# A change to a kernel

A Trainium2 kernel in raw Bass. Each change is traced through the code before it is run; then its result is given, and at the end why.

## The inputs

From the reference program:

~~~python
kernel_name = 'mk_conv_preact_d1_conv_nhwc32_7d4a07'
~~~

The reference program's inputs, by name, type and shape:

~~~text
x: float32 [128, 224, 32, 32]
L0_conv_Wq: float32 [224, 224]
L0_conv_Wk: float32 [224, 224]
L0_conv_Wv: float32 [224, 224]
L0_conv_Wo: float32 [224, 224]
L0_conv_bo: float32 [224]
L0_conv_pos_emb: float32 [1, 1, 8, 16, 16]
L0_conv_scale: float32 [1]
~~~

## The kernel

This version passes the check below. Lines that stand in the diff are not repeated here, as marked.

~~~python
from contextlib import ExitStack
import concourse.bass as bass
from concourse import mybir
from concourse.alu_op_type import AluOpType as ALU
ACT = mybir.ActivationFunctionType
AX = mybir.AxisListType
F32 = mybir.dt.float32
F32R = mybir.dt.float32r
I32 = mybir.dt.int32
F16 = mybir.dt.float16
B, C, HH, WW = 128, 224, 32, 32
WS = 8
NW = HH // WS
TOK = HH * WW
CH, CP = 2, C // 2
HEADS = 8
D = C // HEADS
DP = 32
HG = 2
HPG = HEADS // HG
WIN = NW * NW
PAIRS = 4
TILE = 128
T2 = 2
STEPS = B * TOK // (T2 * TILE)
HALVES = STEPS // 2
HTOK = TOK // 2
G = 16
GROUP_N = C * HH * (WW // G)
EPS = 1e-5
MASK = -1e30
X_SCALE = 16.0
# ... lines 33 to 41 stand in the diff
LOOP_AT = 4
ROUNDS = (STEPS - LOAD_LEAD - LOOP_AT) // PERIOD
LOOP_END = LOOP_AT + ROUNDS * PERIOD
LAST = STEPS + STORE_LAG - 2
def build(nc, x, wq, wk, wv, wo, bo, pos, scale, out):
    ctx = ExitStack()
    with ctx:
        def sb(name, shape, dt=F32):
            return ctx.enter_context(nc.sbuf_tensor(name, shape, dt))
        def sem(name):
            return ctx.enter_context(nc.semaphore(name))
        x_sb = sb("x_sb", [CP, XBUFS, CH, TOK])
        sq = sb("sq", [CP, CH, TOK])
        part = sb("part", [CP, CH, 2 * G])
        st = sb("st", [CP, 2 * G])
        var = sb("var", [CP, G])
        mean_w = sb("mean_w", [CP, WW])
        guess = sb("guess", [CP, G], I32)
        rstd = sb("rstd", [CP, G])
        half_var = sb("half_var", [CP, G])
        three_halves = sb("three_halves", [CP, G])
        newton = sb("newton", [CP, G])
        rstd_t = sb("rstd_t", [CP, TILE])
        xc = sb("xc", [CP, CH, HTOK])
        xn = sb("xn", [CP, CH, HTOK])
        xhi = sb("xhi", [CP, 2, CH, HTOK], F16)
        xlo = sb("xlo", [CP, 2, CH, HTOK], F16)
        q_cut = sb("q_cut", [128, HG, 2, HTOK], F16)
# ... lines 70 to 81 stand in the diff
        wqk_f = sb("wqk_f", [CP, CH, 2 * 256])
        wqk = sb("wqk", [CP, 2, CH, 2 * 256], F16)
        wv_f = sb("wv_f", [CP, CH, C])
        wv_s = sb("wv_s", [CP, 2, CH, C], F16)
        wo_f = sb("wo_f", [128, HG, C])
        wo_s = sb("wo_s", [128, 2, HG, C], F32R)
        bo_sb = sb("bo_sb", [CP, CH])
        scale_sb = sb("scale_sb", [128, 1])
        w_max = sb("w_max", [128, 3])
        w_top = sb("w_top", [128, 3])
        w_pow = sb("w_pow", [128, 3], I32)
        alpha = sb("alpha", [128, 3], I32)
        unscale = sb("unscale", [128, 3])
        s_scale = sb("s_scale", [128, 1])
        pos_f = sb("pos_f", [128, HG, 32])
# ... lines 97 to 116 stand in the diff
        w_scaled = sem("w_scaled")
        w_hi = sem("w_hi")
        w_lo = sem("w_lo")
        summed_x = sem("summed_x")
        squared = sem("squared")
        totals = sem("totals")
        stats = sem("stats")
        refined = sem("refined")
        rstd_ready = sem("rstd_ready")
        centred = sem("centred")
        normed = sem("normed")
        x_hi = sem("x_hi")
        x_lo = sem("x_lo")
# ... lines 130 to 142 stand in the diff
        exped = sem("exped")
# ... lines 144 to 150 stand in the diff
        o_kept = sem("o_kept")
        o_hi = sem("o_hi")
        o_lo = sem("o_lo")
        projected = sem("projected")
        final = sem("final")
        STAT_OPS = 8
        NEWTON = 3
        ROOT_OPS = 4 * NEWTON
        def wait(eng, s, n, i, per_round):
            if isinstance(i, int):
                if n > 0:
                    eng.wait_ge(s, n)
            else:
                assert n > 0
                eng.wait_ge(s, n + i * per_round)
        def rounds(eng, step):
            for t in range(FIRST, LOOP_AT):
                step(t, 0)
            with eng.Fori(0, ROUNDS) as i:
                for t in range(LOOP_AT, LOOP_AT + PERIOD):
                    step(t, i)
            for t in range(LOOP_END, LAST + 1):
                step(t, 0)
        def per_step(eng, s, g, i, each=1):
            wait(eng, s, each * (g + 1), i, each * PERIOD)
        def per_half(eng, s, h, i, each=1):
            wait(eng, s, each * (h + 1), i, each * PERIOD // 2)
        def per_image(eng, s, b, i, each=1):
            wait(eng, s, each * (b + 1), i, each * PERIOD // 4)
        def image_at(t, lead):
            b, r = divmod(t + lead, 4)
            return b if r == 0 and 0 <= b < B else None
        def half_at(t, lead):
            h, r = divmod(t + lead, 2)
            return h if r == 0 and 0 <= h < HALVES else None
        def is_step(g):
# ... lines 187 to 192 stand in the diff
                engine.tensor_tensor(
                    xc[:, ch, :].rearrange("p (r nh w) -> p nh r w", nh=NW, w=WW),
                    x_sb[:, b % XBUFS, ch].rearrange("p (nh r w) -> p nh r w", nh=NW, r=WS)[:, :, hh * 4:hh * 4 + 4, :],
                    mean_w[:, :].unsqueeze(1).unsqueeze(1).broadcast_to((CP, NW, WS // 2, WW)),
                    ALU.subtract).then_inc(centred, 1)
        block = ctx.enter_context(nc.Block())
        @block.sync
        def _(sp):
            sp.wait_ge(zeroed, 8)
            n_w = 0
            def load_weights(dst, src):
                sp.dma_start(dst, src).then_inc(weights_loaded, 16)
            for kind, w in ((0, wq), (1, wk)):
                for ch in range(CH):
                    load_weights(wqk_f[:, ch, kind * 256:kind * 256 + 256].rearrange("p (h d) -> p h d", d=DP)[:, :, 0:D],
                                 w[ch * CP:(ch + 1) * CP, :].rearrange("p (h d) -> p h d", d=D))
                    n_w += 1
            for ch in range(CH):
                load_weights(wv_f[:, ch, :], wv[ch * CP:(ch + 1) * CP, :])
                n_w += 1
            for hg in range(HG):
                for h in range(HPG):
                    row = (hg * HPG + h) * D
                    load_weights(wo_f[h * DP:h * DP + D, hg, :], wo[row:row + D, :])
                    n_w += 1
                for h in range(HPG):
                    for a in range(2):
                        p0 = h * 32 + a * WIN
                        load_weights(pos_f[p0:p0 + WIN, hg, a * WIN:(a + 1) * WIN], pos[0, 0, hg * HPG + h])
                        n_w += 1
            sp.dma_start(bo_sb[:, :], bo.rearrange("(ch p) -> p ch", p=CP),
                         allow_slow_non_contiguous=True).then_inc(weights_loaded, 16)
            load_weights(scale_sb[:, :], scale.partition_broadcast(128))
            assert n_w + 2 == N_WEIGHTS
            def step(t, i):
                b = image_at(t, -STORE_LAG)
                if b is not None:
                    per_step(sp, final, 4 * b + 3, i, CH)
                    sp.dma_start(out[b + i * XBUFS].rearrange("(ch p) y z -> p ch (y z)", p=CP) if isinstance(i, int)
# ... lines 232 to 243 stand in the diff
                    sp.dma_start(x_sb[:, b % XBUFS],
# ... lines 245 to 250 stand in the diff
        @block.tensor
        def _(pe):
            def split_product(dst, w_parts, x_parts, chunks):
                n = 0
                for a, c in PASSES:
                    for ch in range(chunks):
                        last = nc.tensor.matmul(dst, w_parts(a, ch), x_parts(c, ch),
                                                start=(n == 0), stop=(n == 3 * chunks - 1))
                        n += 1
                return last
            x_parts = (xhi, xlo)
            o_parts = (ohi, olo)
            def project_qk(u, j, i):
                h, hg = divmod(u, 2)
# ... lines 265 to 366 stand in the diff
            rounds(pe, step)
# ... lines 368 to 392 stand in the diff
                h = half_at(t, SPLIT_LEAD)
                if h is not None:
                    per_half(act, normed, h, i)
                    per_half(act, qk_done, h - 2, i, 4)
                    per_step(act, v_done, 2 * (h - 2) + 1, i)
                    nc.scalar.activation(xhi[:, h % 2], xn[:, :, :], ACT.Copy).then_inc(x_hi, 1)
                b = image_at(t, SQ_LEAD)
                if b is not None:
                    wait(act, x_loaded[b % XBUFS], 16 * (b // XBUFS + 1), i, 16)
                    per_image(act, summed_x, b - 1, i, 2 * CH)
                    nc.scalar.activation(sq[:, 0, :], x_sb[:, b % XBUFS, 0], ACT.Square).then_inc(squared, 1)
                if is_step(t):
                    per_step(act, shifted, t, i)
                    nc.scalar.activation(sc[:, t % 2], sc[:, t % 2], ACT.Exp).then_inc(exped, 1)
# ... lines 407 to 416 stand in the diff
                if is_step(u):
                    keep_qk(u, 1, i)
                if is_step(t - 1):
# ... lines 420 to 434 stand in the diff
            nc.vector.memset(wqk_f[:, :, :], 0.0).then_inc(zeroed, 1)
            nc.vector.memset(x_scale[:, :], X_SCALE).then_inc(zeroed, 1)
            nc.vector.memset(wo_f[:, :, :], 0.0).then_inc(zeroed, 1)
            nc.vector.memset(pos_f[:, :, :], MASK).then_inc(zeroed, 1)
            nc.vector.memset(ones[:, :], 1.0).then_inc(zeroed, 1)
            nc.vector.memset(three_halves[:, :], 1.5).then_inc(zeroed, 1)
            nc.vector.memset(q_bd[:, :, :, :, :, :].rearrange("p a b c d e -> p (a b c d e)").bitcast(F32), 0.0).then_inc(zeroed, 1)
            nc.vector.memset(w_max[:, :], 0.0).then_inc(zeroed, 1)
            dve.wait_ge(zeroed, 8)
            dve.wait_ge(weights_loaded, 16 * N_WEIGHTS)
            for n, w in enumerate((wqk_f[:, :, 0:256], wqk_f[:, :, 256:512], wv_f[:, :, :])):
                nc.vector.tensor_reduce(w_max[0:CP, n:n + 1], w, AX.XY, ALU.max,
                                        apply_absolute_value=True).then_inc(w_absmax, 1)
            dve.wait_ge(w_allmax, 1)
            n_factor = 0
            def factor(ins):
                nonlocal n_factor
                n_factor += 1
                ins.then_inc(w_factor, 1)
                dve.wait_ge(w_factor, n_factor)
            exponent = 0x7F800000
            factor(nc.vector.tensor_scalar(w_top[:, :], w_top[:, :], 2.0 ** -100, None, ALU.max))
            factor(nc.vector.tensor_scalar(w_pow[:, :], w_top[:, :].bitcast(I32), exponent, None, ALU.bitwise_and))
            factor(nc.vector.tensor_scalar(alpha[:, :], w_pow[:, :], -1.0, float((254 - 1) << 23), ALU.mult, ALU.add))
            factor(nc.vector.tensor_scalar(unscale[:, :], w_pow[:, :].bitcast(F32), 0.125, None, ALU.mult))
            factor(nc.vector.tensor_tensor(s_scale[:, :], unscale[:, 0:1], unscale[:, 1:2], ALU.mult))
            factor(nc.vector.tensor_tensor(s_scale[:, :], s_scale[:, :], scale_sb[:, :], ALU.mult))
            factors = alpha[:, :].bitcast(F32)
            for n, (w, parts) in enumerate(((wqk_f[:, :, 0:256], CP), (wqk_f[:, :, 256:512], CP), (wv_f[:, :, :], CP))):
                nc.vector.tensor_scalar(w, w, factors[0:parts, n:n + 1], None, ALU.mult).then_inc(w_scaled, 1)
            nc.vector.tensor_scalar(wo_f[:, :, :], wo_f[:, :, :], unscale[:, 2:3], None, ALU.mult).then_inc(w_scaled, 1)
            dve.wait_ge(w_hi, 3)
            nc.vector.tensor_copy(pos_sb[:, :, :, :], pos_f[:, :, :].unsqueeze(2).broadcast_to((128, HG, PAIRS, 32))).then_inc(pos_ready, 1)
            dve.wait_ge(pos_ready, 1)
            for parts, full in ((wqk, wqk_f), (wv_s, wv_f), (wo_s, wo_f)):
                nc.vector.tensor_tensor(parts[:, 1], full[:, :, :], parts[:, 0], ALU.subtract).then_inc(w_lo, 1)
            def keep_qk(u, j, i):
                h, hg = divmod(u, 2)
# ... lines 473 to 482 stand in the diff
                make().then_inc(stats, 1)
# ... lines 484 to 490 stand in the diff
                yield lambda: nc.vector.tensor_tensor(var[:, :], var[:, :], msq, ALU.add)
                yield lambda: nc.vector.tensor_scalar(var[:, :], var[:, :], 0.0, EPS, ALU.max, ALU.add)
# ... lines 493 to 508 stand in the diff
                b = g // 4
                if ch == 0:
                    per_step(dve, projected, g, i)
# ... lines 512 to 518 stand in the diff
                if b is None:
                    return
                if ch == 0:
                    wait(dve, x_loaded[b % XBUFS], 16 * (b // XBUFS + 1), i, 16)
                    per_image(dve, totals, b - 1, i)
                nc.vector.tensor_reduce(part[:, ch, 0:G], x_sb[:, b % XBUFS, ch].rearrange(by_group, g=G, w=WW // G),
                                        AX.XY, ALU.add).then_inc(summed_x, 1)
            def group_squares(b, ch, i):
                if b is None:
                    return
                wait(dve, squared, CH * b + ch + 1, i, CH * XBUFS)
# ... lines 530 to 550 stand in the diff
                todo = []
                b_stat = image_at(t, STAT_LEAD)
                if b_stat is not None:
                    per_half(dve, centred, 2 * b_stat - 1, i, CH)
                    per_image(dve, rstd_ready, b_stat - 1, i)
                    todo = list(enumerate(stat_ops(b_stat, i)))
                def small():
                    if todo:
                        if todo[0][0] == 0:
                            per_image(dve, totals, b_stat, i)
                        stat_op(b_stat, i, *todo.pop(0))
                group_sums(image_at(t, RSQ_LEAD), 1, i)
                h = half_at(t, CENTRE_LEAD)
                if h is not None and h % 2 == 0:
                    per_image(dve, stats, h // 2, i, STAT_OPS)
                    per_half(dve, normed, h - 1, i)
                    centre(nc.vector, h, i)
                h = half_at(t, NORM_LEAD)
                if h is not None:
                    per_half(dve, x_hi, h - 1, i)
                    per_half(dve, x_lo, h - 1, i)
                    per_half(dve, centred, h, i, CH)
                    per_image(dve, rstd_ready, h // 2, i)
                    nc.vector.tensor_tensor(
                        xn[:, :, :].rearrange("p ch (r c n) -> p (ch r) c n", c=WS, n=WIN),
                        xc[:, :, :].rearrange("p ch (r n c) -> p (ch r) c n", c=WS, n=WIN),
                        rstd_t[:, :].rearrange("p (c n) -> p c n", n=WIN).unsqueeze(1).broadcast_to((CP, CH * WS // 2, WS, WIN)),
                        ALU.mult).then_inc(normed, 1)
                small()
                if is_step(t):
                    per_step(dve, exped, t, i)
                    nc.vector.reduce_sum(sm[:, t % 2], rows, axis=AX.X).then_inc(row_sum, 1)
                small()
                if is_step(t):
                    per_step(dve, row_sum, t, i)
                    nc.vector.reciprocal(rs[:, t % 2], sm[:, t % 2]).then_inc(inverted, 1)
                small()
# ... lines 588 to 605 stand in the diff
                n = 0
                y = guess[:, :].bitcast(F32)
                for k in range(NEWTON):
                    for make in (lambda: nc.gpsimd.tensor_tensor(newton[:, :], y, y, ALU.mult),
                                 lambda: nc.gpsimd.tensor_tensor(newton[:, :], newton[:, :], half_var[:, :], ALU.mult),
                                 lambda: nc.gpsimd.tensor_tensor(newton[:, :], three_halves[:, :], newton[:, :], ALU.subtract),
                                 lambda: nc.gpsimd.tensor_tensor(rstd[:, :], y, newton[:, :], ALU.mult)):
                        wait(pool, refined, ROOT_OPS * b + n, i, ROOT_OPS * XBUFS)
                        make().then_inc(refined, 1)
                        n += 1
                    y = rstd[:, :]
                per_image(pool, refined, b, i, ROOT_OPS)
                c2 = WS // 2
                by_token = (CP, c2, 2 * NW, NW)
                nc.gpsimd.tensor_tensor(
                    rstd_t[:, :].rearrange("p (c x nw) -> p c x nw", c=c2, nw=NW),
                    rstd[:, :].rearrange("p (nw c) -> p c nw", c=c2).unsqueeze(2).broadcast_to(by_token),
                    x_scale[:, :].unsqueeze(1).unsqueeze(1).broadcast_to(by_token), ALU.mult).then_inc(rstd_ready, 1)
# ... lines 624 to 631 stand in the diff
                by_row = (128, UNIT, 32)
                if is_step(t):
                    per_step(pool, maxed, t, i)
                    nc.gpsimd.tensor_tensor(rows, rows, mx[:, t % 2].unsqueeze(2).broadcast_to(by_row),
                                            ALU.subtract).then_inc(shifted, 1)
                g = t - OUT_LAG
                if is_step(g):
                    per_step(pool, o_hi, g, i)
                    nc.gpsimd.tensor_tensor(olo[:, g % 2], in_x_order(o_f[:, g % 2]), ohi[:, g % 2],
                                            ALU.subtract).then_inc(o_lo, 1)
                split = half_at(t, SPLIT_LEAD) is not None
                if not split:
                    rest_of_values(t + PROJ_LEAD, i)
                if is_step(t):
                    per_step(pool, inverted, t, i)
                    nc.gpsimd.tensor_tensor(rows, rows, rs[:, t % 2].unsqueeze(2).broadcast_to(by_row),
                                            ALU.mult).then_inc(probs, 1)
                b = image_at(t, STAT_LEAD)
                if b is not None:
                    root(b, i)
                b = image_at(t, NORM_LEAD)
                if b is not None:
                    per_image(pool, stats, b, i, STAT_OPS)
                    per_half(pool, normed, 2 * b, i)
                    centre(nc.gpsimd, 2 * b + 1, i)
                h = half_at(t, SPLIT_LEAD)
                if h is not None:
                    per_half(pool, x_hi, h, i)
                    nc.gpsimd.tensor_tensor(xlo[:, h % 2], xn[:, :, :], xhi[:, h % 2],
                                            ALU.subtract).then_inc(x_lo, 1)
                if split:
                    rest_of_values(t + PROJ_LEAD, i)
            pool.wait_ge(zeroed, 8)
            pool.wait_ge(w_absmax, 3)
            nc.gpsimd.partition_all_reduce(w_top[:, :], w_max[:, :], 128, bass.bass_isa.ReduceOp.max).then_inc(w_allmax, 1)
            rounds(pool, step)
N_WEIGHTS = 2 * CH + CH + HG * (HPG + 2 * HPG) + 2
_INS = ["x", "L0_conv_Wq", "L0_conv_Wk", "L0_conv_Wv", "L0_conv_Wo", "L0_conv_bo", "L0_conv_pos_emb", "L0_conv_scale"]
def kernel(**inputs):
    import numpy as np
    import concourse.bacc as bacc
    from concourse.bass_utils import run_bass_kernel_spmd
    nc = bacc.Bacc("TRN2", target_bir_lowering=False, num_devices=1)
    arrays, args = {}, []
    for name in _INS:
        a = np.ascontiguousarray(inputs[name])
        arrays[f"in_{name}"] = a
        args.append(nc.dram_tensor(f"in_{name}", a.shape, F32, kind="ExternalInput").ap())
    out = nc.dram_tensor("out_y", (B, C, HH, WW), F32, kind="ExternalOutput").ap()
    build(nc, *args, out)
    r = run_bass_kernel_spmd(nc, [arrays], core_ids=[0])
    return r.results[0]["out_y"]
~~~

## The check

Each version is built for the chip and then run in the instruction-level simulator with its race detector on. The run must end, and the outputs must be finite and agree with the reference within bounds. A version can fail by a data race, a semaphore race, a deadlock, NaN or inf, wrong values, a read of memory that it has not written, or a refusal by the build. The simulator fills memory that was never written with NaN and refuses most reads of bytes that still belong to an earlier tile.

## Change 1, to the kernel above

~~~diff
--- before.py
+++ after.py
@@ -33,9 +33,9 @@
 PASSES = ((0, 0), (0, 1), (1, 0))
 UNIT = T2 * HG * PAIRS
 XBUFS = 4
-VBUFS = 8
+VT = 2 * T2 * HG
 LOAD_LEAD, RSUM_LEAD, SQ_LEAD, RSQ_LEAD, STAT_LEAD = 10, 9, 9, 8, 7
-CENTRE_LEAD, NORM_LEAD, SPLIT_LEAD, PROJ_LEAD = 6, 5, 4, 3
+CENTRE_LEAD, NORM_LEAD, SPLIT_LEAD, PROJ_LEAD, PLACE_LEAD = 6, 5, 4, 3, 1
 OUT_LAG, FINAL_LAG, STORE_LAG = 2, 3, 6
 PERIOD = 4 * XBUFS
 FIRST = -LOAD_LEAD
@@ -70,12 +70,14 @@
         q_bd = sb("q_bd", [128, 2, HG, 2, HPG, HTOK], F16)
         k_sb = sb("k_sb", [128, 2, HG, 2, HTOK], F16)
         v_f = sb("v_f", [128, T2 * C])
-        v_sb = sb("v_sb", [128, VBUFS, 2, T2 * HG * 128], F16)
+        v_cut = sb("v_cut", [128, 2, 2, HPG * D, VT], F16)
+        v_bd = sb("v_bd", [128, 2, 2, PAIRS, 128, VT], F16)
         sc = sb("sc", [128, 2, UNIT * 32])
         mx = sb("mx", [128, 2, UNIT])
         sm = sb("sm", [128, 2, UNIT])
         rs = sb("rs", [128, 2, UNIT])
-        pt = sb("pt", [128, 2, 2, T2 * HG * 128], F16)
+        pt_f = sb("pt_f", [128, UNIT * 32])
+        pt = sb("pt", [128, 2, 2, UNIT * 32], F16)
         o_f = sb("o_f", [128, 2, T2 * HG, TILE])
         ohi = sb("ohi", [128, 2, T2 * HG, WIN, WS], F32R)
         olo = sb("olo", [128, 2, T2 * HG, WIN, WS], F32R)
@@ -97,20 +99,20 @@
         pos_sb = sb("pos_sb", [128, HG, PAIRS, 32])
         ones = sb("ones", [CP, CP])
         x_scale = sb("x_scale", [CP, 1])
-        ident = sb("ident", [128, 128])
-        ps_qk = ctx.enter_context(nc.psum_tensor("ps_qk", [128, 512], F32))
-        ps_vo = ctx.enter_context(nc.psum_tensor("ps_vo", [128, 512], F32))
-        ps_s = ctx.enter_context(nc.psum_tensor("ps_s", [128, 512], F32))
-        ps_t = ctx.enter_context(nc.psum_tensor("ps_t", [128, 512], F32))
-        ps_pv = ctx.enter_context(nc.psum_tensor("ps_pv", [128, PAIRS, 512], F32))
+        ps_q = ctx.enter_context(nc.psum_tensor("ps_q", [128, HTOK], F32))
+        ps_k = ctx.enter_context(nc.psum_tensor("ps_k", [128, HTOK], F32))
+        ps_qk = (ps_q, ps_k)
+        ps_v = ctx.enter_context(nc.psum_tensor("ps_v", [128, T2, 256], F32))
+        ps_out = ctx.enter_context(nc.psum_tensor("ps_out", [128, 512], F32))
+        ps_s = [ctx.enter_context(nc.psum_tensor(f"ps_s{n}", [128, UNIT * 32], F32)) for n in range(2)]
+        ps_o = ctx.enter_context(nc.psum_tensor("ps_o", [128, UNIT * 32], F32))
+        ps_tot = ctx.enter_context(nc.psum_tensor("ps_tot", [128, 2 * G], F32))
         x_loaded = [sem(f"x_loaded{s}") for s in range(XBUFS)]
         y_stored = [sem(f"y_stored{s}") for s in range(XBUFS)]
         weights_loaded = sem("weights_loaded")
         zeroed = sem("zeroed")
         pos_ready = sem("pos_ready")
-        ident_zero = sem("ident_zero")
         v_zeroed = sem("v_zeroed")
-        ident_ready = sem("ident_ready")
         w_absmax = sem("w_absmax")
         w_allmax = sem("w_allmax")
         w_factor = sem("w_factor")
@@ -130,13 +132,13 @@
         qk_done = sem("qk_done")
         qk_hi = sem("qk_hi")
         qk_kept = sem("qk_kept")
-        q_placed = [sem(f"q_placed{hg}") for hg in range(HG)]
+        q_placed = sem("q_placed")
+        v_placed = sem("v_placed")
         v_done = sem("v_done")
         v_out = sem("v_out")
         v_hi = sem("v_hi")
         v_kept = sem("v_kept")
         scored = sem("scored")
-        part_added = sem("part_added")
         biased = sem("biased")
         maxed = sem("maxed")
         shifted = sem("shifted")
@@ -144,7 +146,7 @@
         row_sum = sem("row_sum")
         inverted = sem("inverted")
         probs = sem("probs")
-        transposed = sem("transposed")
+        turned = sem("turned")
         pt_hi = sem("pt_hi")
         pt_kept = sem("pt_kept")
         pv_done = sem("pv_done")
@@ -187,6 +189,9 @@
             return 0 <= g < STEPS
         def in_x_order(ap):
             return ap.rearrange("p u (c n) -> p u n c", c=WS)
+        def cut_values(u, part):
+            n = (u % 2) * T2 * HG
+            return v_cut[:, (u // 2) % 2, part, :, n:n + T2 * HG].rearrange("p x (t g) -> p t g x", g=HG)
         def centre(engine, h, i):
             b, hh = divmod(h, 2)
             for ch in range(CH):
@@ -232,12 +237,12 @@
                                  else out[bass.ds(b + i * XBUFS, 1)].rearrange("o (ch p) y z -> p (o ch) (y z)", p=CP),
                                  x_sb[:, b % XBUFS]).then_inc(y_stored[b % XBUFS], 16)
                 u = t + PROJ_LEAD
-                if is_step(u):
-                    h, hg = divmod(u, 2)
+                if is_step(u) and u % 2 == 1:
+                    h = u // 2
                     wait(sp, qk_kept, 2 * u + 1, i, 2 * PERIOD)
                     for hd in range(HPG):
                         p = slice(hd * DP, hd * DP + DP)
-                        sp.dma_start(q_bd[p, h % 2, hg, :, hd, :], q_cut[p, hg]).then_inc(q_placed[hg], 16)
+                        sp.dma_start(q_bd[p, h % 2, :, :, hd, :], q_cut[p]).then_inc(q_placed, 16)
                 b = image_at(t, LOAD_LEAD)
                 if b is not None:
                     wait(sp, y_stored[b % XBUFS], 16 * (b // XBUFS), i, 16)
@@ -245,6 +250,14 @@
                                  x[b + i * XBUFS].rearrange("(ch p) y z -> p ch (y z)", p=CP) if isinstance(i, int)
                                  else x[bass.ds(b + i * XBUFS, 1)].rearrange("o (ch p) y z -> p (o ch) (y z)", p=CP)
                                  ).then_inc(x_loaded[b % XBUFS], 16)
+                g = t + PLACE_LEAD
+                if is_step(g):
+                    h, hh = divmod(g, 2)
+                    per_step(sp, v_kept, 2 * h + 1, i)
+                    for pr in (2 * hh, 2 * hh + 1):
+                        for hd in range(HPG):
+                            sp.dma_start(v_bd[hd * 32:hd * 32 + 32, h % 2, :, pr, hd * DP:hd * DP + D, :],
+                                         v_cut[pr * 32:pr * 32 + 32, h % 2, :, hd * D:hd * D + D, :]).then_inc(v_placed, 16)
             rounds(sp, step)
             for s in range(XBUFS):
                 sp.wait_ge(y_stored[s], 16 * (B // XBUFS))
@@ -265,102 +278,85 @@
                 if hg == 0 and j == 0:
                     per_half(pe, x_hi, h, i)
                     per_half(pe, x_lo, h, i)
-                n = 2 * u + j
-                wait(pe, qk_kept, n, i, 2 * PERIOD)
+                wait(pe, qk_kept, 2 * (u - 1) + j + 1, i, 2 * PERIOD)
                 c0 = (j * HG + hg) * 128
-                split_product(ps_qk[:, :], lambda a, ch: wqk[:, a, ch, c0:c0 + 128],
+                split_product(ps_qk[j][:, :], lambda a, ch: wqk[:, a, ch, c0:c0 + 128],
                               lambda c, ch: x_parts[c][:, h % 2, ch, :], CH).then_inc(qk_done, 1)
             def project_v(g, i):
                 h = g // 2
-                if is_step(g - PROJ_LEAD - FINAL_LAG):
-                    per_step(pe, final, g - PROJ_LEAD - FINAL_LAG, i, CH)
-                else:
-                    per_step(pe, v_hi, g - 1, i)
+                per_step(pe, v_hi, g - 1, i)
                 for t2 in range(T2):
                     tok = (g % 2) * 256 + t2 * TILE
-                    last = split_product(ps_vo[:, t2 * 256:t2 * 256 + C],
+                    last = split_product(ps_v[:, t2, 0:C],
                                          lambda a, ch: x_parts[a][:, h % 2, ch, tok:tok + TILE],
                                          lambda c, ch: wv_s[:, c, ch, :], CH)
                 last.then_inc(v_done, 1)
-            def score(g, t2, i):
-                for hg in range(HG):
-                    for pr in range(PAIRS):
-                        pair = ((g % 2) * T2 + t2) * PAIRS + pr
-                        col = (hg * PAIRS + pr) * 64
-                        q_hi, q_lo = (q_bd[:, (g // 2) % 2, hg, a].rearrange("p h (c r) -> p (h c) r", r=HTOK // 32)[:, :, pair]
-                                      for a in range(2))
-                        keys = k_sb[:, (g // 2) % 2, hg, :, pair * 32:pair * 32 + 32]
-                        nc.tensor.matmul(ps_s[:, col:col + 64].rearrange("p (a c) -> p a c", a=2), q_hi, keys,
-                                         start=True, stop=False)
-                        last = nc.tensor.matmul(ps_s[:, col:col + 32], q_lo, keys[:, 0], start=False, stop=True)
-                last.then_inc(scored, 1)
-            def weigh_values(g, t2):
-                for un in (t2 * HG, t2 * HG + 1):
-                    cols = slice(un * 128, un * 128 + 128)
-                    for n, (a, c) in enumerate(PASSES):
+            def score(g):
+                for t2 in range(T2):
+                    for hg in range(HG):
                         for pr in range(PAIRS):
-                            p = slice(pr * 32, pr * 32 + 32)
-                            last = nc.tensor.matmul(ps_pv[:, pr, cols], v_sb[p, g % VBUFS, a, cols], pt[p, g % 2, c, cols],
-                                                    start=(n == 0), stop=(n == 2))
+                            pair = ((g % 2) * T2 + t2) * PAIRS + pr
+                            col = ((t2 * HG + hg) * PAIRS + pr) * 32
+                            for n, (a, c) in enumerate(PASSES):
+                                last = nc.tensor.matmul(
+                                    ps_s[g % 2][:, col:col + 32],
+                                    q_bd[:, (g // 2) % 2, hg, a].rearrange("p h (c r) -> p (h c) r", r=HTOK // 32)[:, :, pair],
+                                    k_sb[:, (g // 2) % 2, hg, c, pair * 32:pair * 32 + 32],
+                                    start=(n == 0), stop=(n == 2))
+                return last
+            def weigh_values(g):
+                for t2 in range(T2):
+                    for hg in range(HG):
+                        for pr in range(PAIRS):
+                            col = ((t2 * HG + hg) * PAIRS + pr) * 32
+                            for n, (a, c) in enumerate(PASSES):
+                                last = nc.tensor.matmul(
+                                    ps_o[:, col:col + 32],
+                                    v_bd[:, (g // 2) % 2, a, pr, :, ((g % 2) * T2 + t2) * HG + hg],
+                                    pt[:, g % 2, c, col:col + 32],
+                                    start=(n == 0), stop=(n == 2))
                 return last
             def step(t, i):
-                if is_step(t - 1):
-                    g = t - 1
-                    per_step(pe, probs, g, i)
-                    per_step(pe, pt_kept, g - 1, i)
-                    for u in range(T2 * HG):
-                        last = nc.tensor.transpose(ps_t[:, u * 128:(u + 1) * 128],
-                                                   sc[:, g % 2, u * 128:(u + 1) * 128], ident[:, :])
-                    last.then_inc(transposed, 1)
-                if is_step(t):
-                    wait(pe, biased, T2 * t + 1, i, T2 * PERIOD)
-                    score(t, 1, i)
                 u = t + PROJ_LEAD
                 if is_step(u):
                     project_qk(u, 0, i)
                     project_v(u, i)
                 if is_step(t - 1):
-                    per_step(pe, pt_kept, t - 1, i)
-                    per_step(pe, v_kept, t - 1, i)
-                    per_step(pe, o_kept, t - 2, i)
-                    weigh_values(t - 1, 0)
+                    g = t - 1
+                    per_step(pe, pt_kept, g, i)
+                    if g % 2 == 0:
+                        per_half(pe, v_placed, g // 2, i, 16 * HPG * PAIRS)
+                    per_step(pe, o_kept, g - 1, i)
+                    per_step(pe, o_hi, g - 1, i)
+                    weigh_values(g).then_inc(pv_done, 1)
                 b = image_at(t, STAT_LEAD)
                 if b is not None:
                     per_image(pe, summed_x, b, i, 2 * CH)
-                    per_step(pe, biased, t, i, T2)
+                    wait(pe, stats, STAT_OPS * (b - 1) + 1, i, STAT_OPS * XBUFS)
                     for ch in range(CH):
-                        last = nc.tensor.matmul(ps_s[0:CP, 0:2 * G], ones[:, :], part[:, ch],
+                        last = nc.tensor.matmul(ps_tot[0:CP, :], ones[:, :], part[:, ch],
                                                 start=(ch == 0), stop=(ch == CH - 1))
                     last.then_inc(totals, 1)
                 if is_step(u):
                     project_qk(u, 1, i)
-                if is_step(t - 1):
-                    weigh_values(t - 1, 1).then_inc(pv_done, 1)
                 g = t + 1
                 if is_step(g):
                     if g % 2 == 0:
-                        per_half(pe, q_placed[0], g // 2, i, 16 * HPG)
-                        per_half(pe, q_placed[1], g // 2, i, 16 * HPG)
+                        per_half(pe, q_placed, g // 2, i, 16 * HPG)
                         per_half(pe, qk_kept, g // 2, i, 4)
-                    per_step(pe, biased, t, i, T2)
-                    b = image_at(t, STAT_LEAD)
-                    if b is not None:
-                        wait(pe, stats, STAT_OPS * b + 1, i, STAT_OPS * XBUFS)
-                    score(g, 0, i)
+                    per_step(pe, biased, g - 2, i)
+                    score(g).then_inc(scored, 1)
                 g = t - OUT_LAG
                 if is_step(g):
                     per_step(pe, o_hi, g, i)
                     per_step(pe, o_lo, g, i)
-                    last_v = min(t + PROJ_LEAD, STEPS - 1)
-                    per_step(pe, v_hi, last_v, i)
-                    if not is_step(u):
-                        per_step(pe, final, g - 1, i, CH)
+                    per_step(pe, final, g - 1, i, CH)
                     for ch in range(CH):
-                        last = split_product(ps_vo[0:CP, ch * 256:ch * 256 + 256],
+                        last = split_product(ps_out[0:CP, ch * 256:ch * 256 + 256],
                                              lambda a, hg: wo_s[:, a, hg, ch * CP:(ch + 1) * CP],
                                              lambda c, hg: o_parts[c][:, g % 2, hg::HG].rearrange("p t (nh nw) c -> p nh t (nw c)", nh=NW), HG)
                     last.then_inc(projected, 1)
-            pe.wait_ge(ident_ready, 1)
+            pe.wait_ge(v_zeroed, 1)
             pe.wait_ge(zeroed, 8)
             pe.wait_ge(w_hi, 3)
             pe.wait_ge(w_lo, 3)
@@ -368,25 +364,19 @@
         @block.scalar
         def _(act):
             act.wait_ge(w_scaled, 4)
-            act.wait_ge(v_zeroed, 1)
             for hi, full in ((wqk, wqk_f), (wv_s, wv_f), (wo_s, wo_f)):
                 nc.scalar.activation(hi[:, 0], full[:, :, :], ACT.Copy).then_inc(w_hi, 1)
             def keep_qk(u, j, i):
                 h, hg = divmod(u, 2)
                 wait(act, qk_done, 2 * u + j + 1, i, 2 * PERIOD)
                 if j == 0:
-                    per_half(act, q_placed[hg], h - 1, i, 16 * HPG)
+                    per_half(act, q_placed, h - 1, i, 16 * HPG)
                     nc.scalar.activation(q_cut[:, hg, 0].rearrange("p (c r) -> p r c", c=32),
-                                         ps_qk[:, :].rearrange("p (r c) -> p r c", c=32), ACT.Copy).then_inc(qk_hi, 1)
+                                         ps_q[:, :].rearrange("p (r c) -> p r c", c=32), ACT.Copy).then_inc(qk_hi, 1)
                 else:
-                    per_step(act, scored, 2 * (h - 2) + 1, i, T2)
-                    nc.scalar.activation(k_sb[:, h % 2, hg, 0], ps_qk[:, :], ACT.Copy).then_inc(qk_hi, 1)
+                    per_step(act, scored, 2 * (h - 2) + 1, i)
+                    nc.scalar.activation(k_sb[:, h % 2, hg, 0], ps_k[:, :], ACT.Copy).then_inc(qk_hi, 1)
             def step(t, i):
-                if is_step(t - 1):
-                    g = t - 1
-                    per_step(act, transposed, g, i)
-                    per_step(act, pv_done, g - 2, i)
-                    nc.scalar.activation(pt[:, g % 2, 0], ps_t[:, :], ACT.Copy).then_inc(pt_hi, 1)
                 u = t + PROJ_LEAD
                 if is_step(u):
                     keep_qk(u, 0, i)
@@ -407,10 +397,10 @@
                 if is_step(u):
                     per_step(act, v_done, u, i)
                     per_step(act, v_kept, u - 1, i)
-                    values = ps_vo[:, :].rearrange("p (t c) -> p t c", t=T2)[:, :, 0:C]
-                    nc.scalar.activation(v_f[:, :].rearrange("p (t c) -> p t c", t=T2), values, ACT.Copy).then_inc(v_out, 1)
-                    nc.scalar.activation(v_sb[:, u % VBUFS, 0].rearrange("p (t h d) -> p t h d", t=T2, d=DP)[:, :, :, 0:D],
-                                         values.rearrange("p t (h d) -> p t h d", d=D), ACT.Copy).then_inc(v_hi, 1)
+                    h = u // 2
+                    per_half(act, v_placed, h - 2, i, 16 * HPG * PAIRS)
+                    nc.scalar.activation(v_f[:, :].rearrange("p (t c) -> p t c", t=T2), ps_v[:, :, 0:C], ACT.Copy).then_inc(v_out, 1)
+                    nc.scalar.activation(cut_values(u, 0), ps_v[:, :, 0:C].rearrange("p t (g x) -> p t g x", g=HG), ACT.Copy).then_inc(v_hi, 1)
                 b = image_at(t, SQ_LEAD)
                 if b is not None:
                     nc.scalar.activation(sq[:, 1, :], x_sb[:, b % XBUFS, 1], ACT.Square).then_inc(squared, 1)
@@ -420,15 +410,12 @@
                     g = t - 1
                     per_step(act, pv_done, g, i)
                     per_step(act, projected, g - 2, i)
-                    for hd in range(HPG):
-                        p = slice(hd * DP, hd * DP + DP)
-                        last = nc.scalar.activation(
-                            o_f[p, g % 2].rearrange("p u (pr i) -> p u pr i", i=32),
-                            ps_pv[p, :, :].rearrange("p pr (u h i) -> p u pr h i", u=T2 * HG, h=HPG)[:, :, :, hd, :],
-                            ACT.Copy)
-                    last.then_inc(o_kept, 1)
-                    per_step(act, o_kept, g, i)
-                    nc.scalar.activation(ohi[:, g % 2], in_x_order(o_f[:, g % 2]), ACT.Copy).then_inc(o_hi, 1)
+                    nc.scalar.activation(o_f[:, g % 2], ps_o[:, :].rearrange("p (u n) -> p u n", u=T2 * HG), ACT.Copy).then_inc(o_kept, 1)
+                    nc.scalar.activation(ohi[:, g % 2], in_x_order(ps_o[:, :].rearrange("p (u n) -> p u n", u=T2 * HG)), ACT.Copy).then_inc(o_hi, 1)
+                if is_step(t):
+                    per_step(act, turned, t, i)
+                    per_step(act, pv_done, t - 2, i)
+                    nc.scalar.activation(pt[:, t % 2, 0], pt_f[:, :], ACT.Copy).then_inc(pt_hi, 1)
             rounds(act, step)
         @block.vector
         def _(dve):
@@ -473,10 +460,10 @@
                 wait(dve, qk_hi, 2 * u + j + 1, i, 2 * PERIOD)
                 if j == 0:
                     out_, hi_ = (q_cut[:, hg, a].rearrange("p (c r) -> p r c", c=32) for a in (1, 0))
-                    nc.vector.tensor_tensor(out_, ps_qk[:, :].rearrange("p (r c) -> p r c", c=32), hi_,
+                    nc.vector.tensor_tensor(out_, ps_q[:, :].rearrange("p (r c) -> p r c", c=32), hi_,
                                             ALU.subtract).then_inc(qk_kept, 1)
                 else:
-                    nc.vector.tensor_tensor(k_sb[:, h % 2, hg, 1], ps_qk[:, :], k_sb[:, h % 2, hg, 0],
+                    nc.vector.tensor_tensor(k_sb[:, h % 2, hg, 1], ps_k[:, :], k_sb[:, h % 2, hg, 0],
                                             ALU.subtract).then_inc(qk_kept, 1)
             def stat_op(b, i, n, make):
                 wait(dve, stats, STAT_OPS * b + n, i, STAT_OPS * XBUFS)
@@ -484,7 +471,7 @@
             def stat_ops(b, i):
                 mean, msq = st[:, 0:G], st[:, G:2 * G]
                 two = (CP, G, WW // G)
-                yield lambda: nc.vector.tensor_scalar(st[:, :], ps_s[0:CP, 0:2 * G], 1.0 / GROUP_N, None, ALU.mult)
+                yield lambda: nc.vector.tensor_scalar(st[:, :], ps_tot[0:CP, :], 1.0 / GROUP_N, None, ALU.mult)
                 yield lambda: nc.vector.tensor_copy(mean_w[:, :].rearrange("p (g w) -> p g w", g=G),
                                                     mean.unsqueeze(2).broadcast_to(two))
                 yield lambda: nc.vector.scalar_tensor_tensor(var[:, :], mean, -1.0, mean, ALU.mult, ALU.mult)
@@ -493,16 +480,6 @@
                 yield lambda: nc.vector.tensor_scalar(half_var[:, :], var[:, :], 0.5, None, ALU.mult)
                 yield lambda: nc.vector.tensor_scalar(guess[:, :], var[:, :].bitcast(I32), 1, None, ALU.logical_shift_right)
                 yield lambda: nc.vector.tensor_scalar(guess[:, :], guess[:, :], -1.0, float(0x5F3759DF), ALU.mult, ALU.add)
-            def add_bias(t, t2, a, i):
-                if not is_step(t):
-                    return
-                n = T2 * t + t2 + 1
-                wait(dve, scored if a == 0 else part_added, n, i, T2 * PERIOD)
-                tile = sc[:, t % 2, t2 * 256:t2 * 256 + 256].rearrange("p (u c) -> p u c", c=32)
-                other = tile if a else pos_sb[:, :, :, :].rearrange("p hg pr c -> p (hg pr) c")
-                nc.vector.scalar_tensor_tensor(
-                    tile, ps_s[:, :].rearrange("p (u a c) -> p u a c", a=2, c=32)[:, :, a, :], s_scale[:, :], other,
-                    ALU.mult, ALU.add).then_inc(biased if a else part_added, 1)
             def add_out(g, ch, i):
                 if not is_step(g):
                     return
@@ -512,7 +489,7 @@
                 r0 = (g % 4) * T2
                 xr = x_sb[:, b % XBUFS, ch].rearrange("p (nh y) -> p nh y", nh=NW)[:, :, r0 * WW:(r0 + T2) * WW]
                 nc.vector.scalar_tensor_tensor(
-                    xr, ps_vo[0:CP, ch * 256:ch * 256 + 256].rearrange("p (nh y) -> p nh y", nh=NW),
+                    xr, ps_out[0:CP, ch * 256:ch * 256 + 256].rearrange("p (nh y) -> p nh y", nh=NW),
                     bo_sb[:, ch:ch + 1], xr, ALU.add, ALU.add).then_inc(final, 1)
             by_group = "p (y g w) -> p g y w"
             def group_sums(b, ch, i):
@@ -530,21 +507,20 @@
                 nc.vector.tensor_reduce(part[:, ch, G:2 * G], sq[:, ch].rearrange(by_group, g=G, w=WW // G),
                                         AX.XY, ALU.add).then_inc(summed_x, 1)
             def step(t, i):
-                add_bias(t, 0, 0, i)
-                add_bias(t, 0, 1, i)
+                rows = sc[:, t % 2].rearrange("p (u c) -> p u c", c=32)
+                if is_step(t):
+                    per_step(dve, scored, t, i)
+                    per_step(dve, turned, t - 2, i)
+                    nc.vector.scalar_tensor_tensor(
+                        sc[:, t % 2].rearrange("p (t2 c) -> p t2 c", t2=T2),
+                        ps_s[t % 2][:, :].rearrange("p (t2 c) -> p t2 c", t2=T2), s_scale[:, :],
+                        pos_sb[:, :, :, :].rearrange("p hg pr c -> p (hg pr c)").unsqueeze(1).broadcast_to((128, T2, HG * PAIRS * 32)),
+                        ALU.mult, ALU.add).then_inc(biased, 1)
+                    per_step(dve, biased, t, i)
+                    nc.vector.reduce_max(mx[:, t % 2], rows, axis=AX.X).then_inc(maxed, 1)
                 add_out(t - FINAL_LAG, 0, i)
                 add_out(t - FINAL_LAG, 1, i)
                 group_squares(image_at(t, STAT_LEAD), 1, i)
-                add_bias(t, 1, 0, i)
-                g = t - 1
-                if is_step(g):
-                    per_step(dve, pt_hi, g, i)
-                    nc.vector.tensor_tensor(pt[:, g % 2, 1], ps_t[:, :], pt[:, g % 2, 0], ALU.subtract).then_inc(pt_kept, 1)
-                add_bias(t, 1, 1, i)
-                rows = sc[:, t % 2].rearrange("p (u c) -> p u c", c=32)
-                if is_step(t):
-                    per_step(dve, biased, t, i, T2)
-                    nc.vector.reduce_max(mx[:, t % 2], rows, axis=AX.X).then_inc(maxed, 1)
                 u = t + PROJ_LEAD
                 if is_step(u):
                     keep_qk(u, 0, i)
@@ -588,18 +564,22 @@
                 group_sums(image_at(t, RSUM_LEAD), 0, i)
                 group_squares(image_at(t, RSQ_LEAD), 0, i)
                 small()
+                if is_step(t):
+                    per_step(dve, probs, t, i)
+                    per_step(dve, pt_kept, t - 1, i)
+                    nc.vector.transpose(pt_f[:, :], sc[:, t % 2]).then_inc(turned, 1)
+                small()
                 if is_step(u):
                     keep_qk(u, 1, i)
+                if is_step(t):
+                    per_step(dve, pt_hi, t, i)
+                    nc.vector.tensor_tensor(pt[:, t % 2, 1], pt_f[:, :], pt[:, t % 2, 0], ALU.subtract).then_inc(pt_kept, 1)
                 while todo:
                     small()
             rounds(dve, step)
         @block.gpsimd
         def _(pool):
-            nc.gpsimd.memset(ident[:, :], 0.0).then_inc(ident_zero, 1)
-            nc.gpsimd.memset(v_sb[:, :, :, :].rearrange("p a b c -> p (a b c)").bitcast(F32), 0.0).then_inc(v_zeroed, 1)
-            pool.wait_ge(ident_zero, 1)
-            nc.gpsimd.affine_select(out=ident[:, :], in_=ident[:, :], compare_op=ALU.not_equal, fill=1.0,
-                                    base=0, pattern=[[-1, 128]], channel_multiplier=1).then_inc(ident_ready, 1)
+            nc.gpsimd.memset(v_bd[:].rearrange("p a b c d e -> p (a b c d e)").bitcast(F32), 0.0).then_inc(v_zeroed, 1)
             def root(b, i):
                 per_image(pool, stats, b, i, STAT_OPS)
                 per_half(pool, normed, 2 * b - 1, i)
@@ -624,8 +604,9 @@
             def rest_of_values(u, i):
                 if is_step(u):
                     per_step(pool, v_hi, u, i)
-                    rest, lead = (v_sb[:, u % VBUFS, a].rearrange("p (h d) -> p h d", d=DP)[:, :, 0:D] for a in (1, 0))
-                    nc.gpsimd.tensor_tensor(rest, v_f[:, :].rearrange("p (h d) -> p h d", d=D), lead,
+                    if u % 2 == 1:
+                        per_step(pool, pv_done, u - 4, i)
+                    nc.gpsimd.tensor_tensor(cut_values(u, 1), v_f[:, :].rearrange("p (t g x) -> p t g x", t=T2, g=HG), cut_values(u, 0),
                                             ALU.subtract).then_inc(v_kept, 1)
             def step(t, i):
                 rows = sc[:, t % 2].rearrange("p (u c) -> p u c", c=32)
~~~

### Trace

1. Hunks in order.
- Constants: `VBUFS` goes; `VT = 2 * T2 * HG` = 8 and `PLACE_LEAD = 1` arrive.
- SBUF: `v_sb` and `ident` go; `v_cut`, `v_bd`, `pt_f` arrive.
- PSUM: new `ps_q`, `ps_k`, `ps_v`, `ps_out`, two `ps_s`, `ps_o`, `ps_tot`.
- Semaphores: `q_placed` becomes one; `v_placed` and `turned` arrive; `ident_*`, `part_added`, `transposed` go.
- SP: one q placement per half on odd `u`; eight `v_bd` DMAs per step.
- PE: three passes per score, no PE transpose, weighing from `v_bd`, totals in `ps_tot`.
- ACT: `cut_values`, `o_f`/`ohi` from `ps_o`, `pt` from `pt_f`.
- DVE: one bias op per step, a 32x32 block transpose, `pt_kept` at the end of the step.
- Pool: memset of `v_bd`, `rest_of_values` into `v_cut`.

2. Space. `v_bd` is 2·2·4·128·8·2 = 32768 B per partition, `v_cut` 7168, `pt_f` 2048, against 16384 + 512 removed. Adding `x_sb` 32768, `q_bd` 32768 and the rest gives about 187 KB, far below the roughly 208 KiB usable. PSUM: the seven 512-column fp32 tensors take a bank each, and `ps_tot` fits in the eighth. All eight banks are used, none twice.

3. Loop count. Printed B = 2 gives STEPS = 8 and ROUNDS = -6 // 16 = -1. These lines are unchanged and belong to the version said to pass, so the remainder treats the steps as one ascending sweep in t.

4. Does the score layout survive? `q_bd` is block diagonal in heads, so `ps_s[g % 2][:, col:col + 32]` holds partitions (head, query) and columns (unit, key). Each three-pass group finishes before the next one starts in that bank, so `start` clearing the bank's bits harms nothing. The bias operand is (128, 2, 256) on all three sides. Bank reuse is closed by `per_step(pe, biased, g - 2, i)`.

5. Does the DVE transpose give the right operand? The Trainium skill's VectorE page says it transposes 32x32 blocks independently. Partition head·32+query, column unit·32+key therefore becomes partition head·32+key, column unit·32+query. `v_bd[hd*32 + key, ..., hd*DP + d, ...]` contracts over (head, key), giving `ps_o` as (head, d) by query. That is what `o_f` and `wo_s` expect.

6. Do the `v_cut` indices agree? `cut_values(u, part)` writes index (u%2)·4 + t·2 + g; PE reads `((g % 2) * T2 + t2) * HG + hg`, the same number. Token partitions `pr*32` match pair order in `k_sb`. Source and destination DMA shapes are both [32, 2, 28, 8]. Values agree.

7. Who fills the padding of `v_bd`? Pool's memset increments `v_zeroed`; PE waits on it before any projection, and `v_done`, `v_hi`, `v_kept` then lead to SP. So the zeroes precede the placement DMAs. Columns 28 to 31 of each head are zero, and all of `ps_o` is written.

8. Probability path. `turned(t)` follows `probs(t)`; `pt_f` is overwritten only after `pt_kept(t-1)`, which itself waited for ACT's `pt_hi`. `sc[t % 2]` is rewritten after `turned(t-2)`. `pt[t % 2]` waits for `pv_done(t-2)`. PE waits for `pt_kept`. Ordered throughout.

9. Output path. `weigh_values` waits for `o_kept(g-1)` and `o_hi(g-1)`, so both ACT reads of `ps_o` are over. `o_f` and `ohi` wait for `projected(g-2)`, which waited for `o_lo`. `ps_out` waits for `final(g-1)`. `ps_tot` is released by the first stat op of image b-1.

10. The merged `q_placed`. Each half issues four DMAs, 64 counts. ACT's `per_half(act, q_placed, h - 1, i, 16 * HPG)` precedes every write of `q_cut` for half h, and SP waits for the resulting `qk_kept`. So half h-1's full count is known before half h's DMAs can be issued. For `q_bd[h % 2]`, `qk_kept` = 4h+3 includes the K keep of u = 2h, which waited for scores through 2(h-2)+1. No later increment can fill an earlier wait.

11. Is the same true of `v_placed`? Each half issues 2 steps × 8 DMAs × 16 = 256 counts, matching `16 * HPG * PAIRS`. The consumer is PE at step 2h+1: `per_half(pe, v_placed, g // 2, i, 16 * HPG * PAIRS)`, needing 256(h+1). For h = 0: SP at t = -1 issues g = 0 (counts to 128), at t = 0 issues g = 1 (to 256), and at t = 1 issues g = 2, belonging to half 1. What holds back that third batch? `per_step(sp, v_kept, 2 * h + 1, i)` with h = 1 needs `v_kept` ≥ 4, produced by Pool for u = 3 in step 0.

12. Following that chain: Pool for u = 3 waits for `v_hi(3)` and `pv_done(u - 4)` = step -1, no wait. ACT for half 1 waits `v_placed` of half -1, no wait. PE's `project_v(3)` sits in step 0, before PE's wait for half 0 in step 1. SP's q wait at t = 0 is `qk_kept` ≥ 7, from DVE step 0, again before it. So no wait establishes that half 0's 256 counts have arrived before half 1's first eight DMAs are issued.

13. In the middle, h = 2: the batch for g = 6 needs u = 7, whose ACT wait is `v_placed(3 - 2)` and whose Pool wait is `pv_done(3)`. Both prove half 1, not half 2. PE's wait for 768 can thus in principle be met by part of half 2 plus early counts of half 3. At the tail, after half 3, no later half exists.

14. Could the queue order save it? All of these come from SP, but the Trainium skill's DMA page says completion is not FIFO per issuing engine, and that a threshold wait on a semaphore shared by two DMAs in flight can pass before the earlier has landed. The weights' shared semaphore is different, since it is waited for only at its total. Here PE could read `v_bd` bytes a half-0 DMA has yet to write.

15. The WAR side of `v_bd`: half h's placement follows `pv_done(2(h-2)+1)` through Pool's odd-u wait, so overwriting is ordered. ACT's `v_placed(h - 2)` wait carries the same shared count as the PE wait.

16. Deadlock check. PE step t needs `pt_kept(t-1)` and placements SP issued by step t-1; SP needs `v_kept` from Pool steps no later than t-2 for those. Pool's `pv_done(t-1)` wait in step t precedes nothing that PE step t's weighing needs. ACT puts the `turned(t)` wait last. No cycle appears.

17. Weighing: arithmetic, space, zeroing and buffer reuse close. What remains is `v_placed`: two halves' DMAs may be in flight on one semaphore while PE waits for an intermediate total. It is a possible ordering rather than one certain on every timing, but a detector working on proven order should report the wait as meetable by different increments, ahead of the dependent `v_bd` race. The forecast is a semaphore race, with doubt over whether the detector treats SP's DMAs as ordered.

Verdict before the run: it fails with a semaphore race (chance of passing: 36 in 100).

### Result

The version failed with a semaphore race.

~~~text
SemaphoreRace: Activation (I-5492) waits for semaphore $132 v_placed >= 256, which can be met by SP (I-108) (incremented it to 144), SP (I-109) (incremented it to 160), SP (I-110) (incremented it to 176), SP (I-111) (incremented it to 192), SP (I-112) (incremented it to 208), SP (I-113) (incremented it to 224), SP (I-114) (incremented it to 240), SP (I-115) (incremented it to 256) and also by SP (I-110) (incremented it to 176), SP (I-111) (incremented it to 192), SP (I-112) (incremented it to 208), SP (I-113) (incremented it to 224), SP (I-114) (incremented it to 240), SP (I-115) (incremented it to 256), SP (I-117) (incremented it to 272), SP (I-118) (incremented it to 288): on hardware the wait may pass after either.
~~~

## Trying a fix

Step 12 found it, and step 15 adds the ACT wait that the message names: v_placed >= 256 should mean all of half 0, but SP's I-117 and I-118, raising it to 272 and 288, are half 1's and may replace counts from I-108 and I-109.

~~~diff
--- before.py
+++ after.py
@@ -134,5 +134,5 @@
         qk_kept = sem("qk_kept")
         q_placed = sem("q_placed")
-        v_placed = sem("v_placed")
+        v_placed = [sem(f"v_placed{s}") for s in range(XBUFS)]
         v_done = sem("v_done")
         v_out = sem("v_out")
@@ -188,4 +188,7 @@
         def is_step(g):
             return 0 <= g < STEPS
+        def values_placed(eng, h, i):
+            each = 16 * HPG * PAIRS
+            wait(eng, v_placed[h % XBUFS], each * (h // XBUFS + 1), i, each * PERIOD // (2 * XBUFS))
         def in_x_order(ap):
             return ap.rearrange("p u (c n) -> p u n c", c=WS)
@@ -258,5 +261,5 @@
                         for hd in range(HPG):
                             sp.dma_start(v_bd[hd * 32:hd * 32 + 32, h % 2, :, pr, hd * DP:hd * DP + D, :],
-                                         v_cut[pr * 32:pr * 32 + 32, h % 2, :, hd * D:hd * D + D, :]).then_inc(v_placed, 16)
+                                         v_cut[pr * 32:pr * 32 + 32, h % 2, :, hd * D:hd * D + D, :]).then_inc(v_placed[h % XBUFS], 16)
             rounds(sp, step)
             for s in range(XBUFS):
@@ -326,5 +329,5 @@
                     per_step(pe, pt_kept, g, i)
                     if g % 2 == 0:
-                        per_half(pe, v_placed, g // 2, i, 16 * HPG * PAIRS)
+                        values_placed(pe, g // 2, i)
                     per_step(pe, o_kept, g - 1, i)
                     per_step(pe, o_hi, g - 1, i)
@@ -399,5 +402,5 @@
                     per_step(act, v_kept, u - 1, i)
                     h = u // 2
-                    per_half(act, v_placed, h - 2, i, 16 * HPG * PAIRS)
+                    values_placed(act, h - 2, i)
                     nc.scalar.activation(v_f[:, :].rearrange("p (t c) -> p t c", t=T2), ps_v[:, :, 0:C], ACT.Copy).then_inc(v_out, 1)
                     nc.scalar.activation(cut_values(u, 0), ps_v[:, :, 0:C].rearrange("p t (g x) -> p t g x", g=HG), ACT.Copy).then_inc(v_hi, 1)
~~~

Half h + 4 is the next user of half h's semaphore, and its DMAs follow ACT's wait for half h through v_hi and v_kept, so no foreign count can fill either wait. A loop round has eight halves, two per semaphore, so waits grow by 512. q_placed needs no split, since ACT waits for half h - 1 before half h. Three extra semaphores and a data race hidden by this message are the remaining risks; the recounted buffers show none. Chance of passing: 85 in 100.

The patched version passed the check.

The pass confirms that a separate semaphore for each of four successive halves closes the reported race and that the check finds no second fault behind it; the patched version was not run on a chip. The patch cures the fault: the DMAs, their order and the overlap of neighbouring halves stay as they were. It takes back nothing of the change and costs three more semaphores.

## Why change 1 failed

The rule, from the message and the Trainium skill's DMA page: a count that is below the total of the DMAs that may be in flight on one semaphore does not show which of them landed, since completion is not FIFO per issuing engine.

Before the change no DMA lay on this path. ACT and Pool wrote `v_sb` themselves, and PE's `v_kept` wait ordered its reads.

On a chip. By that page a chip could be harmed too (not run): ACT could overwrite `v_cut` while a half-0 DMA still reads it, and PE's equal wait could admit unwritten `v_bd` bytes.

The trace in hindsight. Steps 11 and 12 decided it. Step 11's "The consumer is PE" is incomplete: ACT waits for the same total at step 1, and the message names ACT; step 15 sees that wait.

Step 13's "Both prove half 1" is false: half 2's first eight DMAs follow only waits for 256 (ACT's, and PE's behind `pv_done(1)`), so their counts can help meet 512 in the ACT wait and in the PE wait behind `pv_done(3)`.

Step 3 is false: the printed line `B, C, HH, WW = 128, 224, 32, 32` gives B = 128, STEPS = 512 and ROUNDS = 498 // 16 = 31, so a prologue, a loop of 16 steps per round and a tail are run. The deciding steps, t = -1 to 1, lie in the prologue. Step 13's "after half 3, no later half exists" falls with it, since HALVES is 256.

Step 17's claim that buffer reuse closes is false for `v_cut`: ACT's guard against overwriting it while a placement DMA still reads it is the `v_placed` wait that the message names.

Step 17's doubt, whether SP's DMAs count as ordered, is settled for the increments that the message names: they do not. The `v_bd` race named in step 17 is closed in the patched version by the split semaphores.

To carry over. When a change moves buffered data by DMAs that share one counting semaphore, and a wait asks for less than the final total, check that the next buffer's DMAs cannot be issued before some wait proves the previous buffer's full count. Otherwise a threshold below the total of the DMAs that may be in flight does not show which of them landed; such a wait put before the next buffer's DMAs cures it, and so does a semaphore of its own for each buffer that may be in flight, as in the patch.
